# A change to a kernel

A Trainium2 kernel in raw Bass. Each change is traced through the code before it is run; then its result is given, and at the end why.

## The inputs

The reference program's inputs, by name, type and shape:

~~~text
x: float32 [625, 512]
src: int32 [20625]
dst: int32 [20625]
L0_gnn_t0: float32 [1]
L0_gnn_mw1_0: float32 [512, 1024]
L0_gnn_mb1_0: float32 [1024]
L0_gnn_mlg_0: float32 [1024]
L0_gnn_mlb_0: float32 [1024]
L0_gnn_mw2_0: float32 [1024, 512]
L0_gnn_mb2_0: float32 [512]
L0_gnn_t1: float32 [1]
L0_gnn_mw1_1: float32 [512, 1024]
L0_gnn_mb1_1: float32 [1024]
L0_gnn_mlg_1: float32 [1024]
L0_gnn_mlb_1: float32 [1024]
L0_gnn_mw2_1: float32 [1024, 512]
L0_gnn_mb2_1: float32 [512]
L0_gnn_t2: float32 [1]
L0_gnn_mw1_2: float32 [512, 1024]
L0_gnn_mb1_2: float32 [1024]
L0_gnn_mlg_2: float32 [1024]
L0_gnn_mlb_2: float32 [1024]
L0_gnn_mw2_2: float32 [1024, 512]
L0_gnn_mb2_2: float32 [512]
L0_gnn_lng_1: float32 [512]
L0_gnn_lnb_1: float32 [512]
L0_gnn_lng_2: float32 [512]
L0_gnn_lnb_2: float32 [512]
L0_gnn_cw: float32 [1536, 512]
L0_gnn_cb: float32 [512]
L0_mix_Wq: float32 [512, 512]
L0_mix_bq: float32 [512]
L0_mix_Wk: float32 [512, 512]
L0_mix_bk: float32 [512]
L0_mix_Wv: float32 [512, 512]
L0_mix_bv: float32 [512]
L0_mix_Wp: float32 [512, 512]
L0_mix_bp: float32 [512]
L0_mix_gamma_q: float32 [1]
L0_mix_beta_q: float32 [1]
L0_mix_gamma_k: float32 [1]
L0_mix_beta_k: float32 [1]
L0_mix_qG1: float32 [64, 64]
L0_mix_qG2: float32 [64, 64]
L0_mix_kG1: float32 [64, 64]
L0_mix_kG2: float32 [64, 64]
L0_ffn_router_w: float32 [64, 512]
L0_ffn_bias: float32 [64]
L0_ffn_shared_w_gate: float32 [2, 256, 512]
L0_ffn_shared_w_up: float32 [2, 256, 512]
L0_ffn_shared_w_down: float32 [2, 512, 256]
L0_ffn_w_gate: float32 [64, 256, 512]
L0_ffn_w_up: float32 [64, 256, 512]
L0_ffn_w_down: float32 [64, 512, 256]
~~~

## The kernel

This version passes the check below. Parts that the changes do not touch are left out, as marked.

~~~python
from contextlib import ExitStack
import concourse.bass as bass
from concourse import mybir
F32 = mybir.dt.float32
F32R = mybir.dt.float32r
BF16 = mybir.dt.bfloat16
F16 = mybir.dt.float16
I32 = mybir.dt.int32
ACT = mybir.ActivationFunctionType
ALU = mybir.AluOpType
AX = mybir.AxisListType
RMAX = bass.bass_isa.ReduceOp.max
N = 625
T = 125
NT = N // T
D = 512
H = 1024
P = 128
KD = D // P
# ... lines 20 to 33 left out
E = 64
F = 256
TOPK = 6
CAP = int(N * TOPK * 2.0 / E)
# ... lines 38 to 45 left out
NSH = 2 * NT
# ... lines 47 to 51 left out
FT_BANK = [1, 1, 1, 0, 1]
SD_BANK = [7, 4]
RT_BANK = [5, 0, 5, 0, 5]
COL_LG, COL_LB, COL_BQ, COL_BK, COL_S = 0, 24, 48, 52, 56
def gps_kernel(nc, x, src, dst, cols, rows, w1, w2, cw, wmix, gmix, router, rbias, shared, experts, out):
    xn2 = nc.dram_tensor("xn2_scratch", (N, D), F32, kind="Internal").ap()
    yrow = nc.dram_tensor("yrow_scratch", (N * WIDE, D), F32, kind="Internal").ap()
    with ExitStack() as ctx:
# ... lines 60 to 69 left out
        def cut(o, n):
            return slice(o, o + n)
        sems = {}
        def S(name):
            if name not in sems:
                sems[name] = ctx.enter_context(nc.semaphore(name))
            return sems[name]
        RG_WORDS = 5008 + 8192 + 4096 + 10240 + 6250
        rg_at = base[0]
        RG = sb("split_operands", [P, RG_WORDS], F32R)
        o_xt, o_w1, o_cw, o_e, o_at = 0, 5008, 13200, 17296, 27536
        def rg(o, *dims, p=P):
            n = 1
            for q in dims:
                n *= q
            v = RG[0:p, o:o + n]
            if len(dims) == 2:
                v = v.rearrange("p (a b) -> p a b", a=dims[0])
            if len(dims) == 3:
                v = v.rearrange("p (a b c) -> p a b c", a=dims[0], b=dims[1])
            return v
        def pair(o, *dims, p=P):
            n = 1
            for q in dims:
                n *= q
            return rg(o, *dims, p=p), rg(o + n, *dims, p=p)
        XT = pair(o_xt, KD, TP)
        HT = [pair(o_xt + 1000 * i, 4 * T) for i in range(2)]
        RT = [pair(o_xt + 2000, 8 * T), pair(o_e + 8192, 8 * T)]
        XI = pair(o_xt + 4000, 4 * T)
        XI = [XI, XI, XI, HT[1], XI]
        W1 = pair(o_w1, KD, H)
        CW = pair(o_cw, KD, D)
        W2 = pair(o_e, KH, D)
        EX = pair(o_e, NT, D, p=T)
        EM = pair(o_e + 5120, NT, D, p=T)
        AT_hi = rg(o_at, NT, N, p=T)
        AT_lo = rg(o_at + 3125, NT, N, p=T)
        REST = rg(o_at + 3125, N, p=PICKED)
        SEL_rest = rg(o_at + 3752, NT, PICKED, p=T)
        WMA, WMB = pair(o_cw, KD, D), pair(o_at, KD, D)
        VV = pair(o_e, NT, KD * 130, p=T)
        KT = pair(o_e + 5200, KD, TP)
        QT = KT
        PK = pair(o_w1, NT, D, p=T)
        PQ = pair(o_e, KD, TP)
        OT = pair(o_w1, KD, TP)
# ... lines 117 to 122 stand in the diff
        ST = pair(o_at + 5256, 2 * T)
        ring_at = [17296, 17296 + WE, 17296 + 2 * WE, 5008, 5008 + WE, 17296 + 3 * WE]
        RING = [sb(f"expert_weights{r}", [P, WE], F32, at=rg_at + 4 * o) for r, o in enumerate(ring_at)]
        GU_lo = [sb(f"gate_up_lo{r}", [P, WA], F32R, at=rg_at + 4 * o) for r, o in enumerate(ring_at)]
        GU_hi = [rg(o_xt + WA * i, WA) for i in range(2)]
        XO = sb("x_out", [T, NT, D], F32)
        XC = sb("x_cur", [T, NT, D], F32)
        fg_at = base[0]
        FG = sb("work", [P, 13312], F32)
        def fg(o, *dims, p=P):
            n = 1
            for q in dims:
                n *= q
            v = FG[0:p, o:o + n]
            if len(dims) == 2:
                v = v.rearrange("p (a b) -> p a b", a=dims[0])
            if len(dims) == 3:
                v = v.rearrange("p (a b c) -> p a b c", a=dims[0], b=dims[1])
            return v
        HN = fg(0, NT, D, p=T)
        STG = [fg(2560 + 2048 * i, 2048) for i in range(2)]
        BC1_all = fg(6656, H)
        BC2_all, BCG_all, BCB_all = [fg(7680 + 512 * i, D) for i in range(3)]
        BC1, BC2, BCG, BCB = [v[0:T] for v in (BC1_all, BC2_all, BCG_all, BCB_all)]
        YY = [fg(9216 + 1024 * i, H, p=T) for i in range(2)]
        RR = fg(11264, 8 * T)
        EE = [fg(11264 + 512 * i, D, p=T) for i in range(2)]
        EE_first = [fg(9728 + 1024 * i, D, p=T) for i in range(2)]
        EP = [fg(12288 + 512 * i, D, p=T) for i in range(2)]
        LN = fg(12288, D, p=T)
        LN2 = fg(12800, D, p=T)
        DEN = [LN, LN2]
        MT = [fg(9216 + 1024 * i, 512) for i in range(2)]
        MT2 = [fg(9728 + 1024 * i, 512) for i in range(2)]
        MT3 = [fg(11264 + 512 * i, 512) for i in range(2)]
        PREP = sb("adjacency_prep", [P, 2154], F32, at=rg_at + 4 * (o_at + 4096))
        iota_i = PREP[0:T, 0:N + 1].bitcast(I32)
        gidx_i = PREP[0:1, cut(626, 2 * CH)].rearrange("p (a b) -> p a b", a=2).bitcast(I32)
        gidx = PREP[0:1, cut(956, 2 * CH)].rearrange("p (a b) -> p a b", a=2)
        member = PREP[0:T, cut(1286, 2 * CH)].bitcast(BF16)
        message_z = PREP[0:T, cut(1616, D)]
        los, his = [fg(2560 + 700 * i, NT - 1, CH, p=1) for i in range(2)]
        gsteps = fg(3960, NT, NG, p=1)
        srcf, dst_neg = [fg(4130 + 2 * CH * i, 2 * CH, p=T) for i in range(2)]
        iota_h = FG[0:T, 4790:4790 + 313].bitcast(F16)
        steps = FG[0:T, 5104:5104 + 313].bitcast(F16)
        one_hot_src = FG[0:T, 6656:6656 + G * 313].bitcast(BF16).rearrange("p (g n) -> p g n", g=G)
        step_dst = FG[0:T, 8224:8224 + G * 63].bitcast(BF16).rearrange("p (g n) -> p g n", g=G)
        srci = fg(8544, CH, p=T).bitcast(I32)
        dsti = fg(8712, CH, p=T).bitcast(I32)
        adj = FG[0:T, cut(9216, 2 * N)].rearrange("p (i s n) -> p i s n", i=2, s=NT)
        cum = [fg(o, NT, T + 1, p=T) for o in (5418, 10466)]
        zero_b = FG[0:T, 8880:9136].bitcast(BF16)
# ... lines 176 to 181 stand in the diff
        GATK = fg(12320, NT, TOPK, p=T)
        PICK = fg(4096, NT, E, p=T)
        SIL = [fg(7720 + 256 * i, F, p=P) for i in range(2)]
        HG = [fg(8232 + 256 * i, F, p=P) for i in range(2)]
        HTF = [fg(8744 + 256 * i, 2 * CAP) for i in range(2)]
        before_tile = FG[0:T, 8544:8544 + 63].bitcast(BF16)
        SELP = sb("selected", [T, PICKED * NT], F32R, at=fg_at + 4 * 8608)
        SEL_first = SELP[:].rearrange("p (s r) -> p s r", s=NT)
        many = FG[0:T, 8860:8863].bitcast(BF16)
        degree, degree_tile = [fg(8864 + 6 * i, NT, p=T) for i in range(2)]
        slot = fg(11096, PICKED, p=T)
        slot_i = fg(11160, PICKED, p=T).bitcast(I32)
        ESP = sb("selected_rows", [PICKED, 2 * D], F32R, at=fg_at + 4 * 10240)
        ES = ESP[:].rearrange("p (a n) -> p a n", a=2)
        XEP = sb("expert_x", [P, 4 * KD * CAP], F32R, at=fg_at + 4 * 5632)
        XE = [[XEP[:, cut(KD * CAP * (2 * i + part), KD * CAP)] for part in range(2)] for i in range(2)]
        XG = [fg((10216, 2048)[i // 4] + 512 * (i % 4), D, p=CAP) for i in range(AHEAD)]
        OS = [fg(0 + 512 * i, D, p=CAP) for i in range(4)]
        YL = [rg(o, NT, D, p=T).bitcast(F32) for o in (11152, 11152 + NT * D, 29584)] + [XC] + [
            rg(ring_at[r], NT, D, p=T).bitcast(F32) for r in (4, 5)]
        ident = sb("ident", [P, P], F32)
        colp = sb("colp", [P, NW], F32)
        gb = sb("gb", [P, 8], F32)
        mhalf = sb("mhalf", [T, NT], F32)
        tiny = sb("tiny", [T, 1], F32)
        zero_c = sb("zero_c", [T, 1], F32)
        one_c = sb("one_c", [T, 1], F32)
        stats = sb("stats", [T, NT, 2, 6], F32)
        mv = sb("mv", [T, NT, 2], F32)
        rstd = sb("rstd", [T, NT], F32)
        st_m = sb("st_m", [T, 2, 6], F32)
        mv_m = sb("mv_m", [T, 4], F32)
        st_o = sb("st_o", [T, 1, 6], F32)
        mv_o = sb("mv_o", [T, 4], F32)
        zmx = sb("zmx", [T, NT + 3], F32)
        lohi = sb("lohi", [1, 3, NT], F32)
        lohi_i = sb("lohi_i", [1, 3, NT], I32)
        ones_b = sb("ones_b", [T, P], BF16)
        tok_i = sb("tok_i", [CAP, E], I32)
        row_i = sb("row_i", [CAP, E], I32)
        RBC_all = sb("router_bias", [P, E], F32)
# ... lines 223 to 228 left out
        ps = ctx.enter_context(nc.psum_tensor("ps", [P, 8, 512], F32))
        pe, dve, act, pool, sp = nc.tensor, nc.vector, nc.scalar, nc.gpsimd, nc.sync
        def f(ap):
            return ap.bitcast(F32)
# ... lines 233 to 293 left out
        for L in range(NL):
# ... lines 295 to 312 left out
        def split_hi(name):
# ... lines 314 to 318 left out
            act.activation(plan[i][2][0], staged(i), ACT.Copy).then_inc(S("weight_hi"), 1)
        def split_lo(name, q):
            i = order[name]
            q.wait_ge(S("weight_hi"), i + 1)
            if i:
                q.wait_ge(S("weight_lo"), i)
            q.tensor_tensor(plan[i][2][1], staged(i), f(plan[i][2][0]), ALU.subtract).then_inc(S("weight_lo"), 1)
# ... lines 326 to 355 left out
        def _(eng):
# ... lines 357 to 407 left out
            sp.dma_start(RW[:], router.rearrange("(k p) n -> p k n", p=P)).then_inc(S("rw_in"), 16)
            load("sg0")
            load("sd0")
            def store_x(t):
                sp.wait_ge(S("fin_norm"), t + 1)
# ... lines 413 to 419 left out
            weights_of = [experts[e] for e in range(E)]
            def load_gate_up(e):
                if e >= RINGS:
                    sp.wait_ge(S("gu_ps"), NSH + e - RINGS + 1)
# ... lines 424 to 428 left out
            for e in range(RINGS):
# ... lines 430 to 434 left out
                if e == RINGS - 1:
                    sp.wait_ge(S("gu_ps"), NSH)
                load_gate_up(e)
                load_down(e)
            for e in range(RINGS, E):
# ... lines 440 to 443 left out
            for e in range(E - TOPK - 3, E - TOPK):
                scattered(e)
            for k in range(TOPK):
                scattered(E - TOPK + k)
# ... lines 448 to 458 left out
        def _(eng):
# ... lines 460 to 475 left out
            for t in range(NT):
                for part in range(2):
                    last = pool.memset(f(VV[part][:, t, :]).rearrange("p (c n) -> p c n", c=KD)[:, :, 0:130:129], 1.0 - part)
# ... lines 479 to 504 left out
            for j in range(NT):
                pool.wait_ge(S("adj_sb"), j + 1)
                g1(pool.tensor_tensor(degree_tile if j else degree, cum[j % 2][:, :, T], cum[j % 2][:, :, 0], ALU.subtract))
                pool.sem_inc(S("degree"), 1)
# ... lines 509 to 579 left out
            for n in range(1, NSH - 2):
# ... lines 581 to 598 left out
            shared_add(NSH - 2)
            shared_add(NSH - 1)
            for e in range(E):
                scatter(e)
                if e + AHEAD < E:
                    gather(e + AHEAD)
        @block.scalar
        def _(eng):
# ... lines 607 to 609 left out
            def tr_hi(t):
                act.wait_ge(S("xt_tr"), t + 1)
                act.activation(XT[0][:, :, cut(t * T, T)], ps[:, t % 2, 0:KD * T].rearrange("p (k n) -> p k n", k=KD),
                               ACT.Copy).then_inc(S("xt_hi"), 1)
            def v_hi(t):
                act.wait_ge(S("v_sb"), t + 1)
                act.activation(values(VV[0], t), by_pair(MT[t % 2]), ACT.Copy).then_inc(S("v_hi"), 1)
# ... lines 617 to 643 left out
            def proj_hi(u):
# ... lines 645 to 649 left out
                act.activation(KT[0][:, c, cut(n0, nn)], MT2[u % 2][:, 0:nn], ACT.Copy).then_inc(S("kt_hi"), 1)
# ... lines 651 to 653 left out
            def pk_scale(t):
# ... lines 655 to 657 left out
                act.activation(by_pair(MT[t % 2]), phi_k_banks(t)[:, :, 0, :], ACT.Copy, scale=0.125).then_inc(S("pk_a"), 1)
            def pk_square(t):
                act.wait_ge(S("pk_ab"), t + 1)
                a1(act.activation(MT3[t % 2][0:T, :], MT3[t % 2][0:T, :], ACT.Square))
                act.activation(PK[0][:, t, :], MT3[t % 2][0:T, :], ACT.Copy).then_inc(S("pk_hi"), 1)
            def pq_scale(u):
# ... lines 664 to 667 left out
                act.activation(MT[u % 2][:, 0:nn], ps[:, 2 + u % 2, 0:nn], ACT.Copy, scale=0.125).then_inc(S("pk_a"), 1)
            def pq_square(u):
# ... lines 670 to 673 left out
                act.activation(PQ[0][:, c, cut(n0, nn)], MT3[u % 2][:, 0:nn], ACT.Copy).then_inc(S("pk_hi"), 1)
# ... lines 675 to 701 left out
            for h in range(2):
                last = act.activation(kv_block(KV[0], h), kv_part(h), ACT.Copy)
# ... lines 704 to 717 left out
            def attn_hi(t):
                act.wait_ge(S("xt_tr"), NT + t + 1)
                act.activation(OT[0][:, :, cut(t * T, T)], ps[:, t % 2, 0:KD * T].rearrange("p (k n) -> p k n", k=KD),
                               ACT.Copy).then_inc(S("xt_hi"), 1)
# ... lines 722 to 727 left out
            def weighted_hi(L, s):
                act.wait_ge(S("em"), NT * L + s + 1)
                act.activation(EM[0][:, s, :], EP[s % 2], ACT.Copy).then_inc(S("em_hi"), 1)
            def exponential_hi(L, s):
                act.wait_ge(S("exp"), NT * L + s + 1)
                act.activation(EX[0][:, s, :], exp_at(L, s), ACT.Copy).then_inc(S("e_hi"), 1)
            def adj_copy(j):
# ... lines 735 to 738 left out
                act.activation(cum[j % 2][:, 0:4, :], ps[0:T, 2 * (j % 2), 0:4 * (T + 1)].rearrange("p (s n) -> p s n", s=4),
                               ACT.Copy, scale=0.5)
                act.activation(cum[j % 2][:, 4, :], ps[0:T, 2 * (j % 2) + 1, 0:T + 1], ACT.Copy, scale=0.5).then_inc(S("adj_sb"), 1)
            def adj_to_hi(j):
                act.wait_ge(S("adj_diff"), j + 1)
                act.activation(AT_hi[:, :, cut(j * T, T)], adj[:, j % 2, :, :], ACT.Copy).then_inc(S("adj_hi"), 1)
# ... lines 745 to 778 left out
            for L in range(NL):
# ... lines 780 to 792 left out
                for i in range(2):
                    last = act.activation(ES[:, i, :], ps[0:PICKED, 4 + i, :], ACT.Copy)
                last.then_inc(S("picked"), 1)
                if not L:
                    act.wait_ge(S("rest_ps"), 1)
                    for h, (n0, nn) in enumerate(REST_HALVES):
                        last = act.activation(REST[:, cut(n0 + h, nn - h)], ps[0:PICKED, 6 + h, h:nn], ACT.Copy)
                    last.then_inc(S("rest"), 1)
                    act.activation(SEL_rest, f(SEL_first), ACT.Copy).then_inc(S("rest"), 1)
# ... lines 802 to 808 left out
                def h_hi(i):
                    act.wait_ge(S("h_tr"), NT * L + i + 1)
                    act.activation(HT[i % 2][0], ps[:, 4, 0:4 * T], ACT.Copy).then_inc(S("ht_hi"), 1)
# ... lines 812 to 824 left out
                def r_hi(i):
                    n = NT * L + i
                    if i >= 2:
                        act.wait_ge(S("w2_ps"), n - 1)
                    elif L:
                        act.wait_ge(S("w2_ps"), NT * L)
                    for h in range(2):
                        act.wait_ge(S("relu"), 2 * n + h + 1)
                        act.activation(RT[i % 2][0][:, cut(500 * h, 500)], RR[:, cut(500 * h, 500)], ACT.Copy).then_inc(S("r_hi"), 1)
                def xi_hi(i):
                    act.wait_ge(S("x_tr"), NT * L + i + 1)
                    act.activation(XI[i][0], ps[:, 6, 0:4 * T], ACT.Copy).then_inc(S("xi_hi"), 1)
                denominator(0)
                denominator(1)
                split_hi(f"cw_{L}")
                denominator(2)
                h_hi(0)
                denominator(3)
                h_hi(1)
                denominator(4)
                split_hi(f"w2_{L}0")
                split_hi(f"w2_{L}1")
                h_hi(2)
                y_norm(0)
                h_hi(3)
                for i in range(NT):
                    if i == 1:
                        h_hi(4)
                    relu(i, 0)
                    if i == 2 or i == 3:
                        xi_hi(i - 2)
                    relu(i, 1)
                    r_hi(i)
                    if i + 1 < NT:
                        y_norm(i + 1)
                if L < NL - 1:
                    for i in range(2, NT):
                        xi_hi(i)
            def fin_hi(t):
# ... lines 864 to 877 stand in the diff
                    act.wait_ge(S("hg"), n - 1)
                act.activation(SIL[n % 2][0:T, :], ps[0:T, 2 + n % 2, 0:F], ACT.Silu).then_inc(S("silu"), 1)
            def shared_hi(n):
                act.wait_ge(S("ht_ps"), n + 1)
                act.activation(ST[0], ps[:, 6, 0:2 * T], ACT.Copy).then_inc(S("s_t_hi"), 1)
            def shared_out(n):
                act.wait_ge(S("shared_ps"), n + 1)
                if n >= 2:
                    act.wait_ge(S("shared_add"), n - 1)
                act.activation(SHO[n % 2], ps[0:T, SD_BANK[n % 2], :], ACT.Copy, scale=0.5).then_inc(S("shared_sb"), 1)
            def gate_up_hi(e):
                act.wait_ge(S(f"load_in{e % RINGS}"), 16 * (e // RINGS) + 16)
                if e >= 2:
                    act.wait_ge(S("gu_ps"), NSH + e - 1)
                act.activation(GU_hi[e % 2], RING[e % RINGS][:, 0:WA], ACT.Copy).then_inc(S("weight_hi"), 1)
            def xe_hi(e):
                act.wait_ge(S("xe_ps"), e + 1)
                act.wait_ge(S("gu_ps"), NSH + e - 1)
                act.activation(XE[e % 2][0], ps[:, e % 2, 0:KD * CAP], ACT.Copy).then_inc(S("xe_hi"), 1)
            def silu(e):
                act.wait_ge(S("gu_ps"), NSH + e + 1)
                act.wait_ge(S("hg"), NSH + e - 1)
                act.activation(SIL[e % 2][0:CAP, :], ps[0:CAP, 2 + e % 2, 0:F], ACT.Silu).then_inc(S("silu"), 1)
            def scale(e):
                act.wait_ge(S("o_ps"), e + 1)
                if e == 2:
                    act.wait_ge(S("shared_add"), NSH)
                if e >= 4:
                    act.wait_ge(S(f"y_out{e % 4}"), 16 * (e // 4))
# ... lines 907 to 913 stand in the diff
            shared_silu(1)
            for v, b, n in ((KEYT[:, 0:4 * T], 1, 4), (KEYT[:, 4 * T:N], 0, 1)):
                act.wait_ge(S("key_ps"), NT)
                act.activation(v, ps[0:E, b, 0:n * T], ACT.Copy, scale=-1.0).then_inc(S("key_sb"), 1)
            shared_hi(1)
            shared_out(0)
            for n in range(2, NSH):
                shared_silu(n)
                shared_hi(n)
                shared_out(n - 1)
                if n in (5, 7):
                    gate_up_hi(n // 7)
            shared_out(NSH - 1)
            act.wait_ge(S("log_max"), NT)
            for t in range(NT):
                last = act.activation(LOG[:, t, :], LOG[:, t, :], ACT.Exp, bias=rsm[:, 0, cut(t, 1)], accum_out=rsm[:, 1, cut(t, 1)])
            last.then_inc(S("log_exp"), 1)
            xe_hi(0)
            xe_hi(1)
            for e in range(E):
                silu(e)
                if e + 2 < E:
                    gate_up_hi(e + 2)
                if e >= 1:
                    scale(e - 1)
                if e + 2 < E:
                    xe_hi(e + 2)
            scale(E - 1)
        @block.vector
        def _(eng):
            def row_var(t):
                v1(dve.bn_stats(stats[:, t, 0, :], XO[:, t, :]))
                v1(dve.bn_aggr(mv[:, t, :], stats[:, t, 0, :]))
                dve.tensor_scalar(mv[:, t, 1:2], mv[:, t, 1:2], 1e-5, None, ALU.add).then_inc(S("in_var"), 1)
            def row_norm(t):
                dve.wait_ge(S("in_rstd"), max(t, 1))
                dve.tensor_scalar(XC[:, t, :], XO[:, t, :], mv[:, t, 0:1], rstd[:, cut(t, 1)],
                                  ALU.subtract, ALU.mult).then_inc(S("in_norm"), 1)
            def tr_lo(t):
                dve.wait_ge(S("xt_hi"), t + 1)
                dve.tensor_tensor(XT[1][:, :, cut(t * T, T)], ps[:, t % 2, 0:KD * T].rearrange("p (k n) -> p k n", k=KD),
                                  f(XT[0][:, :, cut(t * T, T)]), ALU.subtract).then_inc(S("xt_lo"), 1)
# ... lines 956 to 972 left out
            dve.sem_inc(S("one_hot_free"), G)
# ... lines 974 to 990 left out
            split_lo("wv0", dve)
            split_lo("wv1", dve)
# ... lines 993 to 1006 left out
            split_lo("wk0", dve)
# ... lines 1008 to 1013 left out
            split_lo("wk1", dve)
            v_sum(3)
            v_low(2)
            split_lo("g", dve)
# ... lines 1018 to 1050 left out
            split_lo("wq", dve)
# ... lines 1052 to 1066 left out
            split_lo("wp", dve)
# ... lines 1068 to 1140 left out
            for t in range(NT + 1):
                if t < NT:
# ... lines 1143 to 1153 left out
                    dve.sem_inc(S("attn"), 1)
                if t == 0:
                    pq_low(7)
                if t >= 1:
                    dve.wait_ge(S("xt_hi"), NT + t)
                    dve.tensor_tensor(OT[1][:, :, cut((t - 1) * T, T)], ps[:, (t - 1) % 2, 0:KD * T].rearrange("p (k n) -> p k n", k=KD),
                                      f(OT[0][:, :, cut((t - 1) * T, T)]), ALU.subtract).then_inc(S("xt_lo"), 1)
# ... lines 1161 to 1203 left out
            def cw_add(L, t):
                dve.wait_ge(S("cw_ps"), NT * L + t + 1)
                dve.tensor_tensor(XO[:, t, :], XO[:, t, :], ps[0:T, CW_BANK[t], :], ALU.add).then_inc(S("cw_add"), 1)
# ... lines 1207 to 1214 left out
            for L in range(NL):
# ... lines 1216 to 1218 left out
                for s in range(0 if L else 2, NT + 1):
                    if s == 3:
                        if L:
                            cw_add(L - 1, NT - 2)
# ... lines 1223 to 1232 left out
                if L:
                    cw_add(L - 1, NT - 1)
# ... lines 1235 to 1266 left out
                def x_new(t):
# ... lines 1268 to 1272 left out
                    dve.sem_inc(S("x_next"), 1)
# ... lines 1274 to 1279 left out
                def fin_stats(t):
                    dve.wait_ge(S("cw_add"), NT * (NL - 1) + t + 1)
                    v1(dve.bn_stats(stats[:, t, 0, :], XO[:, t, :]))
                    v1(dve.bn_aggr(mv[:, t, :], stats[:, t, 0, :]))
                    dve.tensor_scalar(mv[:, t, 1:2], mv[:, t, 1:2], 1e-5, None, ALU.add).then_inc(S("fin_var"), 1)
                def fin_norm(t):
                    dve.wait_ge(S("fin_rstd"), t + 1)
                    dve.tensor_scalar(XC[:, t, :], XO[:, t, :], mv[:, t, 0:1], rstd[:, cut(t, 1)],
                                      ALU.subtract, ALU.mult).then_inc(S("fin_norm"), 1)
# ... lines 1289 to 1295 left out
                dve.wait_ge(S("rows_in"), 32 + 64 * L)
                y_half(0, 0)
                y_half(0, 1)
                h_lo(2)
                y_half(1, 0)
                y_half(1, 1)
                h_lo(3)
                r_lo(0, 0)
                y_half(2, 0)
                r_lo(0, 1)
                y_half(2, 1)
                h_lo(4)
                r_lo(1, 0)
                r_lo(1, 1)
                for i in range(2):
                    x_stats(i)
                    x_new(i)
                    if i:
                        cw_add(L, i - 1)
                    y_half(i + 3, 0)
                    y_half(i + 3, 1)
                    if i and L == NL - 1:
                        fin_stats(0)
                    r_lo(i + 2, 0)
                    if i and L == NL - 1:
                        fin_norm(0)
                    xi_lo(L, i)
                    r_lo(i + 2, 1)
                x_stats(2)
                x_new(2)
                cw_add(L, 1)
                if L == NL - 1:
                    break
                r_lo(4, 0)
                r_lo(4, 1)
                for i in range(3, NT):
                    x_stats(i)
                    xi_lo(L, i - 1)
# ... lines 1334 to 1340 stand in the diff
                dve.wait_ge(S("router_ps"), t + 1)
                v1(dve.tensor_tensor(LOG[:, t, :], ps[0:T, RT_BANK[t], 0:E], RBC, ALU.add))
                v1(dve.max(r8[:, t, :], LOG[:, t, :]))
                dve.tensor_scalar(rsm[:, 0, cut(t, 1)], r8[:, t, 0:1], -1.0, None, ALU.mult).then_inc(S("log_max"), 1)
                v1(dve.memset(r8[:, t, TOPK:8], 3.0e38))
                v1(dve.match_replace(MRP[:, t, :], r8[:, t, :], LOG[:, t, :], -3.0e38))
                v1(dve.tensor_scalar(MSK[:, t, :], MRP[:, t, :], -3.0e38, -1.0 / WIDE, ALU.is_equal, ALU.mult))
                v1(dve.tensor_tensor_scan(KRK[:, t, :], ones_e, MSK[:, t, :], 0.0, ALU.mult, ALU.add))
                dve.scalar_tensor_tensor(out=KEY[:, t, :], in0=KRK[:, t, :], scalar=nid[:, cut(t, 1)], in1=MSK[:, t, :],
                                         op0=ALU.add, op1=ALU.mult).then_inc(S("key"), 1)
            def shared_lo(n):
                dve.wait_ge(S("s_t_hi"), n + 1)
                dve.tensor_tensor(ST[1], ps[:, 6, 0:2 * T], f(ST[0]), ALU.subtract).then_inc(S("s_t_lo"), 1)
            def shared_mul(n):
                dve.wait_ge(S("silu"), n + 1)
                if n >= 2:
                    dve.wait_ge(S("ht_ps"), n - 1)
                dve.tensor_tensor(HG[n % 2][0:T, :], ps[0:T, 2 + n % 2, F:2 * F], SIL[n % 2][0:T, :], ALU.mult).then_inc(S("hg"), 1)
            def take_eight(r):
                v1(dve.max(TBL[:, cut(8 * r, 8)], KEYT[:, 8 * r:N]))
                if 8 * r + 8 < CAP:
                    v1(dve.match_replace(KEYT[:, 8 * r:N], TBL[:, cut(8 * r, 8)], KEYT[:, 8 * r:N], 0.0))
            L = NL - 1
            fin_stats(1)
            r_lo(4, 0)
            fin_norm(1)
            r_lo(4, 1)
            fin_lo(0)
            x_stats(3)
            xi_lo(L, 2)
            x_new(3)
            fin_lo(1)
            split_lo("sg0", dve)
            x_stats(4)
            xi_lo(L, 3)
            x_new(4)
            dve.memset(ones_e, 1.0)
            dve.wait_ge(S("rbias_in"), 16)
            choose(0)
# ... lines 1380 to 1418 stand in the diff
            def xe_lo(e):
                dve.wait_ge(S("xe_hi"), e + 1)
                dve.tensor_tensor(XE[e % 2][1], ps[:, e % 2, 0:KD * CAP], f(XE[e % 2][0]), ALU.subtract).then_inc(S("xe_lo"), 1)
            def gated(e):
                dve.wait_ge(S("silu"), NSH + e + 1)
                dve.wait_ge(S("ht_ps"), NSH + e - 1)
                dve.tensor_tensor(HG[e % 2][0:CAP, :], ps[0:CAP, 2 + e % 2, F:2 * F], SIL[e % 2][0:CAP, :], ALU.mult).then_inc(S("hg"), 1)
                dve.wait_ge(S("ht_ps"), NSH + e + 1)
                if e >= 2:
                    dve.wait_ge(S("o_ps"), e - 1)
                dve.tensor_copy(HTF[e % 2], ps[:, 4 + e % 2, 0:2 * CAP]).then_inc(S("ht_sb"), 1)
            def gates(step):
                if step == 0:
                    dve.wait_ge(S("log_exp"), 1)
                    v1(dve.tensor_tensor(LOG, LOG, MSK, ALU.mult))
                    v1(dve.tensor_reduce(rsm[:, 2, :], LOG, axis=AX.X, op=ALU.add))
                    v1(dve.scalar_tensor_tensor(out=rsm[:, 3, :], in0=rsm[:, 1, :], scalar=-1e-9 / WIDE, in1=rsm[:, 2, :],
                                                op0=ALU.mult, op1=ALU.add))
                    v1(dve.reciprocal(rsm[:, 3, :], rsm[:, 3, :]))
                elif step == 1:
                    v1(dve.tensor_tensor(LOG, LOG, rsm[:, 3, :].unsqueeze(2).to_broadcast([T, NT, E]), ALU.mult))
                else:
                    k = step - 2
                    v1(dve.scalar_tensor_tensor(out=PICK, in0=KRK, scalar=-(k + 1.0) / WIDE, in1=LOG, op0=ALU.is_equal, op1=ALU.mult))
                    v1(dve.tensor_reduce(GATK[:, :, k], PICK, axis=AX.X, op=ALU.add))
            def loaded(k):
                return 16 * len(range(k % RINGS, E, RINGS))
            def add_rows(k, t):
                return dve.scalar_tensor_tensor(out=XO[:, t, :], in0=YL[k][:, t, :], scalar=GATK[:, t, cut(k, 1)], in1=XO[:, t, :],
                                                op0=ALU.mult, op1=ALU.add)
            def add_choice(k):
                dve.wait_ge(S(f"load_in{k}"), loaded(k) + 32)
                for t in range(NT):
# ... lines 1452 to 1457 stand in the diff
            xe_lo(1)
            for e in range(E):
                gated(e)
                if e + 2 < E:
                    gate_up_lo(e + 2)
                    xe_lo(e + 2)
                if 2 <= e < 4 + TOPK:
                    gates(e - 2)
                if e == E - 2:
                    dve.wait_ge(S("shared_add"), NSH)
                    add_choice(0)
            for k in range(1, TOPK - 1):
                add_choice(k)
            for t in range(NT):
                k = TOPK - 1 + t // 3
                dve.wait_ge(S(f"load_in{k}"), loaded(k) + (64 if t // 3 else 96))
                add_rows(TOPK - 1, t).then_inc(S("y_sum"), 1)
        @block.tensor
        def _(eng):
            def tr_x(t):
                pe.wait_ge(S("in_norm"), t + 1)
                if t >= 2:
                    pe.wait_ge(S("xt_lo"), t - 1)
                for k in range(KD):
                    last = pe.transpose(ps[:, t % 2, cut(k * T, T)], XC[:, t, cut(k * P, P)], ident[0:T, 0:T])
                last.then_inc(S("xt_tr"), 1)
            def values_of(t):
                pe.wait_ge(S("xt_lo"), t + 1)
                if t >= 2:
                    pe.wait_ge(S("v_sb"), t - 1)
                for k in range(KD):
                    if t == 0 and k % 2 == 0:
                        weights(f"wv{k // 2}")
                    last = mm3(ps[0:T, 2 + t % 2, :], sub(XT, A_, k, cut(t * T, T)), sub(WMA, A_, k, A_), k == 0, k == KD - 1)
                    if k == 1 and 2 <= t + 1 < NT:
                        tr_x(t + 1)
                last.then_inc(S("v_ps"), 1)
# ... lines 1495 to 1546 left out
            def attn_transpose(t):
                pe.wait_ge(S("attn"), t + 1)
                if t >= 2:
                    pe.wait_ge(S("xt_lo"), NT + t - 1)
# ... lines 1551 to 1555 left out
            def mix_out(t):
                pe.wait_ge(S("xt_lo"), NT + t + 1)
# ... lines 1558 to 1628 left out
            for L in range(NL):
# ... lines 1630 to 1637 left out
                def pick():
                    if L:
                        pe.wait_ge(S("cw_add"), NT * L - 1)
# ... lines 1641 to 1708 left out
                def times_cw(i):
                    n = NT * L + i
                    pe.wait_ge(S("xi_lo"), n + 1)
                    if n >= 1:
                        pe.wait_ge(S("cw_add"), n if CW_BANK[i] == 7 and i < 4 else n - 1)
# ... lines 1714 to 1736 left out
                if L:
                    pe.wait_ge(S("cw_add"), NT * L)
# ... lines 1739 to 1748 left out
                h_tr(1)
                weights(f"w1_{L}1")
                times_w1(0)
                h_tr(2)
                times_w1(1)
                h_tr(3)
                y_transpose(0)
                times_w1(2)
                h_tr(4)
                y_transpose(1)
                weights(f"w2_{L}1")
                times_w2(0)
                times_w1(3)
                y_transpose(2)
                x_transpose(0)
                times_w2(1)
                times_cw(0)
                times_w1(4)
                y_transpose(3)
                x_transpose(1)
                times_w2(2)
                times_cw(1)
                y_transpose(4)
                if L == NL - 1:
                    break
                times_w2(3)
                x_transpose(2)
                times_w2(4)
                x_transpose(3)
                times_cw(2)
                times_cw(3)
                x_transpose(4)
                times_cw(4)
            def fin_transpose(t):
                pe.wait_ge(S("fin_norm"), t + 1)
                if t == 0:
                    pe.wait_ge(S("y_sb"), 2 * NT * NL)
                elif t == 3:
# ... lines 1787 to 1797 stand in the diff
                elif t == 1:
                    pe.wait_ge(S("w2_sb"), NT * NL)
# ... lines 1800 to 1815 stand in the diff
                    last = mm3(ps[0:T, 2 + n % 2, :], sub(XF, A_, k, cut(t * T, T)), sub(SG[s], A_, k, A_), k == 0, k == KD - 1)
                last.then_inc(S("gu_ps"), 1)
            def shared_transpose(n):
                pe.wait_ge(S("hg"), n + 1)
                for k in range(2):
                    last = pe.transpose(ps[:, 6, cut(k * T, T)], HG[n % 2][0:T, cut(k * P, P)], ident[0:T, 0:T])
                last.then_inc(S("ht_ps"), 1)
            def shared_down(n):
                s, t = divmod(n, NT)
                if t == 0:
                    weights(f"sd{s}")
                pe.wait_ge(S("s_t_lo"), n + 1)
                if n >= 2:
                    pe.wait_ge(S("shared_sb"), n - 1)
                else:
                    pe.wait_ge(S("cw_add"), NT * NL)
                for k in range(2):
                    last = mm3(ps[0:T, SD_BANK[n % 2], :], sub(ST, A_, cut(k * T, T)), sub(SD[s], A_, k, A_), k == 0, k == 1)
                last.then_inc(S("shared_ps"), 1)
            def key_transposes():
                pe.wait_ge(S("xt_lo"), 3 * NT)
                for t in range(NT):
                    pe.wait_ge(S("key"), t + 1)
                    pe.transpose(ps[0:E, t // 4 ^ 1, cut(t % 4 * T, T)], KEY[:, t, :], ident[0:T, 0:T]).then_inc(S("key_ps"), 1)
            fin_transpose(0)
            times_w2(3)
            x_transpose(2)
            fin_transpose(1)
            route(0)
            times_w2(4)
            x_transpose(3)
            route(1)
            times_cw(2)
            x_transpose(4)
            times_cw(3)
            times_cw(4)
# ... lines 1852 to 1859 stand in the diff
            shared_up(1)
            key_transposes()
            shared_down(0)
# ... lines 1863 to 1872 stand in the diff
                pe.wait_ge(S(f"xg_in{e % AHEAD}"), 16 * (e // AHEAD) + 16)
                if e >= 2:
                    pe.wait_ge(S("xe_lo"), e - 1)
                for k in range(KD):
                    last = pe.transpose(ps[:, e % 2, cut(k * CAP, CAP)], XG[e % AHEAD][:, cut(k * P, P)], ident[0:CAP, 0:CAP])
                last.then_inc(S("xe_ps"), 1)
            def gate_up(e):
                pe.wait_ge(S("weight_lo"), len(plan) + e + 1)
                pe.wait_ge(S("xe_lo"), e + 1)
                pe.wait_ge(S("hg"), NSH + e - 1)
                for k in range(KD):
                    last = mm3(ps[0:CAP, 2 + e % 2, :], sub(XE[e % 2], A_, cut(k * CAP, CAP)),
                               (GU_hi[e % 2][:, cut(512 * k, 512)], GU_lo[e % RINGS][:, cut(512 * k, 512)]), k == 0, k == KD - 1)
                last.then_inc(S("gu_ps"), 1)
            def down(e):
                pe.wait_ge(S(f"load_in{RINGS + e % RINGS}"), 16 * (e // RINGS) + 16)
                pe.wait_ge(S("ht_sb"), e + 1)
                if e >= 2:
                    pe.wait_ge(S("scaled"), e - 1)
                for k in range(2):
                    last = pe.matmul(ps[0:CAP, 6 + e % 2, :], HTF[e % 2][:, cut(k * CAP, CAP)], RING[e % RINGS][:, cut(WA + 512 * k, 512)],
                                     start=(k == 0), stop=(k == 1))
                last.then_inc(S("o_ps"), 1)
            def transpose_h(e):
                pe.wait_ge(S("hg"), NSH + e + 1)
                if e >= 2:
                    pe.wait_ge(S("ht_sb"), e - 1)
                for k in range(2):
                    last = pe.transpose(ps[:, 4 + e % 2, cut(k * CAP, CAP)], HG[e % 2][0:CAP, cut(k * P, P)], ident[0:CAP, 0:CAP])
                last.then_inc(S("ht_ps"), 1)
            pe.wait_ge(S("key_sb"), 2)
            pe.wait_ge(S("shared_sb"), NSH)
            transpose_x(0)
            transpose_x(1)
            for e in range(E):
                gate_up(e)
                if e >= 1:
                    down(e - 1)
                transpose_h(e)
                if e + 2 < E:
                    transpose_x(e + 2)
            down(E - 1)
# ... lines 1915 to 1932 left out
    for L in range(1, NL):
# ... lines 1934 to 1953 left out
~~~

## The check

Each version is built for the chip and then run in the instruction-level simulator with its race detector on. The run must end, and the outputs must be finite and agree with the reference within bounds. A version can fail by a data race, a semaphore race, a deadlock, NaN or inf, wrong values, a read of memory that it has not written, or a refusal by the build. The simulator fills memory that was never written with NaN and refuses most reads of bytes that still belong to an earlier tile.

## Change 1, to the kernel above

~~~diff
--- before.py
+++ after.py
@@ -117,6 +117,7 @@
         KV = pair(o_w1 + 5120, KD, 256)
         GM = pair(o_w1 + 7168, 4, P)
         XF = pair(o_at, KD, N)
+        XF_BUFFER = [0, 1, 2, 0, 1]
         RW = sb("router_weights", [P, KD, E], F32, at=rg_at + 4 * (o_at + 5000))
         SG = [pair(o_w1 + 6144 * s, KD, 2 * F) for s in range(2)]
         SD = [pair(o_w1 + 6144 * s + 4096, 2, D) for s in range(2)]
@@ -176,6 +177,7 @@
         MRP, KEY = [fg(320 * i, NT, E, p=T) for i in range(2)]
         ones_e = fg(640, E, p=T)
         SHO = [fg(1024 + 512 * i, D, p=T) for i in range(2)]
+        XFULL = [fg(o, KD, T) for o in (6656, 7156, 2048)]
         KEYT = fg(5632, N, p=E)
         TBL = fg(6272, 120, p=E)
         LOG, MSK, KRK = [fg(9240 + 320 * i, NT, E, p=T) for i in range(3)]
@@ -864,14 +866,22 @@
                 act.wait_ge(S("xt_tr"), 2 * NT + t + 1)
                 act.activation(XF[0][:, :, cut(t * T, T)], ps[:, FT_BANK[t], 0:KD * T].rearrange("p (k n) -> p k n", k=KD),
                                ACT.Copy).then_inc(S("xt_hi"), 1)
+            def fin_full(t):
+                if t >= 3:
+                    act.wait_ge(S("router_ps"), t - 2)
+                act.activation(XFULL[XF_BUFFER[t]], ps[:, FT_BANK[t], 0:KD * T].rearrange("p (k n) -> p k n", k=KD),
+                               ACT.Copy).then_inc(S("xf_full"), 1)
             fin_hi(0)
+            fin_full(0)
             split_hi("sg0")
             xi_hi(2)
             fin_hi(1)
+            fin_full(1)
             split_hi("sd0")
             for i in range(3, NT):
                 xi_hi(i)
             fin_hi(2)
+            fin_full(2)
             def shared_silu(n):
                 act.wait_ge(S("gu_ps"), n + 1)
                 if n >= 2:
@@ -907,7 +917,9 @@
                 act.activation(OS[e % 4], ps[0:CAP, 6 + e % 2, 0:D], ACT.Copy).then_inc(S("scaled"), 1)
             shared_silu(0)
             fin_hi(3)
+            fin_full(3)
             fin_hi(4)
+            fin_full(4)
             shared_hi(0)
             split_hi("sg1")
             split_hi("sd1")
@@ -1334,7 +1346,7 @@
                     x_new(i)
                 cw_add(L, 2)
             def fin_lo(t):
-                dve.wait_ge(S("xt_hi"), 2 * NT + t + 1)
+                dve.wait_ge(S("xf_full"), t + 1)
                 dve.tensor_tensor(XF[1][:, :, cut(t * T, T)], ps[:, FT_BANK[t], 0:KD * T].rearrange("p (k n) -> p k n", k=KD),
                                   f(XF[0][:, :, cut(t * T, T)]), ALU.subtract).then_inc(S("xt_lo"), 1)
             def choose(t):
@@ -1380,39 +1392,38 @@
             xi_lo(L, 4)
             cw_add(L, 2)
             fin_stats(2)
-            split_lo("sd0", dve)
+            cw_add(L, 3)
+            fin_norm(2)
+            fin_stats(3)
             choose(1)
-            fin_norm(2)
-            cw_add(L, 3)
-            fin_stats(3)
             cw_add(L, 4)
             fin_norm(3)
             fin_stats(4)
             fin_lo(2)
             fin_norm(4)
             shared_mul(0)
+            choose(2)
             fin_lo(3)
             fin_lo(4)
-            choose(2)
             choose(3)
             choose(4)
+            split_lo("sd0", dve)
             shared_lo(0)
             shared_mul(1)
             dve.wait_ge(S("key_sb"), 2)
-            taken = 0
-            for n in range(1, NSH - 1):
-                for part in range(2):
-                    if part:
-                        shared_lo(n)
-                    if taken < 15:
-                        take_eight(taken)
-                        taken += 1
-                        if taken == 15:
-                            dve.sem_inc(S("table_sb"), 1)
+            rounds = iter(range(15))
+            take_eight(next(rounds))
+            for n in range(1, NSH - 2):
+                take_eight(next(rounds))
+                shared_lo(n)
+                take_eight(next(rounds))
+                if n == NSH - 3:
+                    dve.sem_inc(S("table_sb"), 1)
                 shared_mul(n + 1)
             dve.wait_ge(S("table_ps"), 1)
             dve.tensor_scalar(tok_i[:], ps[0:CAP, 5, 0:E], -float(WIDE), FIRST, ALU.mult, ALU.add)
             dve.tensor_scalar(row_i[:], ps[0:CAP, 5, 0:E], -float(WIDE * WIDE), FIRST * WIDE, ALU.mult, ALU.add).then_inc(S("tables"), 1)
+            shared_lo(NSH - 2)
             def gate_up_lo(e):
                 dve.wait_ge(S("weight_hi"), len(plan) + e + 1)
                 dve.tensor_tensor(GU_lo[e % RINGS][:], RING[e % RINGS][:, 0:WA], f(GU_hi[e % 2]), ALU.subtract).then_inc(S("weight_lo"), 1)
@@ -1452,6 +1463,7 @@
                     last = add_rows(k, t)
                 v1(last)
             gate_up_lo(0)
+            shared_mul(NSH - 1)
             shared_lo(NSH - 1)
             gate_up_lo(1)
             xe_lo(0)
@@ -1787,11 +1799,14 @@
                     pe.wait_ge(S("log_max"), 2)
                 else:
                     pe.wait_ge(S("xt_lo"), 2 * NT + min(t, 3))
+                    pe.wait_ge(S("xf_full"), min(t, 3))
                 for k in range(KD):
                     last = pe.transpose(ps[:, FT_BANK[t], cut(k * T, T)], XC[:, t, cut(k * P, P)], ident[0:T, 0:T])
                 last.then_inc(S("xt_tr"), 1)
             def route(t):
-                pe.wait_ge(S("xt_lo"), 2 * NT + t + 1)
+                pe.wait_ge(S("xf_full"), t + 1)
+                if t == 3:
+                    pe.wait_ge(S("xt_lo"), 2 * NT + t + 1)
                 if t == 0:
                     pe.wait_ge(S("rw_in"), 48)
                     pe.wait_ge(S("w2_sb"), NT * NL - 1)
@@ -1800,16 +1815,15 @@
                 elif t != 3:
                     pe.wait_ge(S("log_max"), t - 1)
                 for k in range(KD):
-                    for part in range(2):
-                        last = pe.matmul(ps[0:T, RT_BANK[t], 0:E], f(XF[part][:, k, cut(t * T, T)]), RW[:, k, :],
-                                         start=(k == 0 and part == 0), stop=(k == KD - 1 and part == 1))
+                    last = pe.matmul(ps[0:T, RT_BANK[t], 0:E], XFULL[XF_BUFFER[t]][:, k, :], RW[:, k, :],
+                                     start=k == 0, stop=k == KD - 1)
                 last.then_inc(S("router_ps"), 1)
             def shared_up(n):
                 s, t = divmod(n, NT)
                 if t == 0:
                     weights(f"sg{s}")
-                if n == 0:
-                    pe.wait_ge(S("xt_lo"), 2 * NT + 1)
+                if n < NT:
+                    pe.wait_ge(S("xt_lo"), 2 * NT + n + 1)
                 if n >= 2:
                     pe.wait_ge(S("hg"), n - 1)
                 for k in range(KD):
@@ -1852,8 +1866,8 @@
             fin_transpose(2)
             shared_up(0)
             fin_transpose(3)
+            route(2)
             fin_transpose(4)
-            route(2)
             shared_transpose(0)
             route(3)
             route(4)
@@ -1863,10 +1877,10 @@
             shared_transpose(1)
             for n in range(2, NSH):
                 shared_up(n)
-                if n == NSH - 1:
+                shared_down(n - 1)
+                if n == NSH - 2:
                     pe.wait_ge(S("table_sb"), 1)
                     pe.transpose(ps[0:CAP, 5, 0:E], TBL[:, 0:CAP], ident[0:E, 0:E]).then_inc(S("table_ps"), 1)
-                shared_down(n - 1)
                 shared_transpose(n)
             shared_down(NSH - 1)
             def transpose_x(e):
~~~

### Trace

**Step 1. The hunks.**
- Names: `XF_BUFFER = [0, 1, 2, 0, 1]`; `XFULL` in FG at words 6656, 7156 and 2048, 500 words each.
- ACT: new `fin_full(t)` after each `fin_hi(t)`, incrementing new semaphore `xf_full`.
- DVE: `fin_lo` waits on `xf_full`. `cw_add(L, 3)`, `fin_norm(2)`, `fin_stats(3)`, `choose(1)`, `choose(2)` and `split_lo("sd0")` move. The `take_eight` loop is rewritten; `shared_lo(8)` follows the tables and `shared_mul(9)` follows `gate_up_lo(0)`.
- PE: `fin_transpose` also waits on `xf_full`; `route` reads `XFULL` with four matmuls; `shared_up` waits per tile; `route(2)` precedes `fin_transpose(4)`; the table transpose moves to n = 8, after `shared_down(7)`.

**Step 2. XFULL extents.** The buffers are 6656..7156, 7156..7656 and 2048..2548. TBL ends at 6392, SIL starts at 7720, SHO ends at 2048 and STG[0] starts at 2560, so none is touched. Overlaps remain with BC1 (6656..7680), `one_hot_src` (from 6656), HN[:, 4] (2048..2560), XEP (CAP = 117, 5632..7504) and XG[4] (2048..2560, if AHEAD exceeds 4).

**Step 3. Earlier owners.** Is BC1 still read when `fin_full(0)` writes? That write follows `fin_hi(0)`, which needs `fin_transpose(0)`, and that waits on `fin_norm` and on `y_sb` at 2*NT*NL. `fin_norm(0)` is behind `y_half(4, 1)` on DVE. The bodies reading BC1 are left out, but its y work precedes this point. HN[:, 4]: `fin_full(2)` needs `fin_norm(2)`, which DVE issues after `x_new(4)`, and ACT itself has passed `h_hi(4)`. Both starts are ordered.

**Step 4. Later owners.** `xe_hi(0)` waits on `xe_ps` 1, and `transpose_x(0)` follows all `route` calls on PE, whose matmuls complete in program order. Gathers into XG need the tables; `tables` follows `table_ps`, again behind every route. XEP and the gathers into XG arrive late enough.

**Step 5. Buffer reuse.** `fin_full(3)` writes buffer 0 after `router_ps` >= 1, so `route(0)` has read it. `fin_full(4)` writes buffer 1 after `router_ps` >= 2. Buffer 2 is written once. `route(t)` waits `xf_full` >= t+1. Writer and reader agree: ACT writes fp32 from PSUM, PE reads fp32 SBUF, and `start=k == 0` opens each group. Dropping the hi/lo sum leaves the same value, unrounded.

**Step 6. Banks.** FT_BANK is 1,1,1,0,1. The Trainium skill's PSUM page makes two engines on one bank and quadrant an error, even for two reads. `fin_lo(t)` on DVE waits `xf_full` t+1, so both ACT reads are over. `fin_transpose(1)`, `(2)` and `(4)` wait `xt_lo` and `xf_full` at 1, 2 and 3, covering bank 1. `fin_transpose(3)` uses bank 0 and waits `log_max` 2, after `choose(1)` read it. `route(3)` also writes bank 0: its `xt_lo` >= 2NT+4 implies `fin_lo(3)` and hence `fin_full(3)`. `route(2)` and `route(4)` write bank 5 after `log_max` 1 and 3. Key transposes wait `xt_lo` 3NT before bank 1, and the bank 0 one waits `key` 5.
Did `route(0)` lose something with `xt_lo` removed? It still waits `w2_sb` NT*NL-1 and `route(1)` waits NT*NL; the incrementer is left out, yet those waits are unchanged and so is the `y_sb` wait before both. No lost edge appears in print.

**Step 7. Cycle through the router section.** DVE: `cw_add(3)` needs `times_cw(3)`, whose `cw_add` wait is met by `cw_add(1)`; its input needs `xi_hi(3)`, ahead of `fin_hi(2)` on ACT. Then `fin_norm(2)`, `fin_stats(3)`; `choose(1)` needs `route(1)`, which PE runs before `times_cw(2)`. `cw_add(4)`, `fin_norm(3)`, `fin_stats(4)`; `fin_lo(2)` needs `xf_full` 3, reachable after `fin_transpose(2)`. `fin_norm(4)`, then `shared_mul(0)` needs `shared_silu(0)`, and `shared_up(0)` needs only `xt_lo` 2NT+1 and sg0. `choose(2)` needs `route(2)`, now before `fin_transpose(4)`, itself after `fin_transpose(3)`, whose needs (`fin_norm` 4, `log_max` 2) are met. `fin_lo(3)` and `fin_lo(4)` follow; `route(4)` gets `log_max` 3 from the earlier `choose(2)`. No cycle.

**Step 8. `split_lo("sd0")` moved late.** Does KEYT now overwrite its staging? sd0 is 2*D = 1024 words. In STG[1] it covers 4608..5632 and KEYT starts at 5632; in STG[0] it is lower still. No overlap. The parity and `load` waits are left out. `shared_down(0)` needs sd0 only after `key_transposes`. ACT's `split_hi("sd1")` may need sd0's slot free, but DVE reaches `split_lo("sd0")` after `choose(4)`, which does not depend on sd1. `shared_mul(1)`, needing `silu` 2 beyond those splits, comes after it.

**Step 9. Shared up waits.** `shared_up(0)` waits 2NT+1, `shared_up(1)` 2NT+2, `shared_up(4)` 3NT; for n >= 5 the whole XF is already known. This replaces the waits `route` formerly gave.

**Step 10. Rounds.** NSH = 10. One round, then n = 1..7 with two each: 1 + 14 = 15, all rounds taken, none over. `table_sb` fires at n = 7. `shared_mul` runs 2..8 there, `shared_lo` 1..7, then 8; then mul 9 and lo 9: each once, in order. Each `take_eight` uses v1 for its own chain.

**Step 11. Tail.** PE n = 8: `shared_up(8)` needs `hg` 7; `shared_down(7)` needs `s_t_lo` 8 from `shared_lo(7)`; the table transpose needs `table_sb` 1, issued just after it on DVE; `shared_transpose(8)` needs `hg` 9, issued before DVE blocks on `table_ps`. DVE then writes the tables and runs `shared_lo(8)` (`s_t_hi` 9, from `ht_ps` 9). PE n = 9: `shared_up(9)` has `hg` 8, `shared_down(8)` has `s_t_lo` 9. `shared_transpose(9)` needs `shared_mul(9)`, which is behind `gate_up_lo(0)`; that needs `gate_up_hi(0)`, run by ACT at n = 5 on `load_in0`. Its load waits are partly left out, but only ring 5 shows `gu_ps` NSH, and `shared_up(9)` precedes the blocked transpose. `ST` stays safe: `shared_down(n-1)` still precedes `shared_transpose(n)`, which gates `shared_hi(n)`. Bank 5 has no other user then.

**Step 12. Expert entry.** `gate_up(0)` waits `hg` 9, covering `shared_mul(8)` in bank 2; `gate_up(1)` waits 10, covering `shared_mul(9)` in bank 3. `silu(0)` and `silu(1)` wait the same counts for SIL. Pool's `shared_add(8)` and `(9)` follow its loop, and `shared_out(9)` needs only `shared_add` 8, reached in the loop ending at n = 7.

**Step 13. Weighing.** No fault follows from the printed lines. The riskiest new access is `fin_full` writing into BC1 and HN words; `fin_hi`'s wait on `xt_tr`, fed by `fin_norm`, closes it, and `act.wait_ge(S("router_ps"), t - 2)` closes reuse. Hidden readers of BC1 and hidden staging waits leave some doubt. The forecast is a pass.

Verdict before the run: it passes the check (chance of passing: 86 in 100).

### Result

The version passed the check. It also gave the right result on a Trainium2 chip.

## Why change 1 passed

A near version failed with a data race:

~~~text
PsumBankConflict: PSUM bank conflict (core 0): DVE READ(ps) and the earlier Activation READ(ps) both use PSUM bank 1, partitions 0-31, and nothing orders them: the earlier instruction is Activation instruction #565 and engine DVE is only synchronized with Activation instructions through #564.
Prior Instruction I-2530 : ACT Activation out=[dt.float32@work_65_set+6656:[[13312, 128], [1, 500]]] in=[dt.float32@ps_set+512:[[4096, 128], [1, 500]], 0, 1, 0] func=ActivationFunctionType.Copy  update:S[xf_full]++1
[cut]
~~~

From that version to this one:

~~~diff
--- before.py
+++ after.py
@@ -1347,5 +1347,5 @@
                 cw_add(L, 2)
             def fin_lo(t):
-                dve.wait_ge(S("xt_hi"), 2 * NT + t + 1)
+                dve.wait_ge(S("xf_full"), t + 1)
                 dve.tensor_tensor(XF[1][:, :, cut(t * T, T)], ps[:, FT_BANK[t], 0:KD * T].rearrange("p (k n) -> p k n", k=KD),
                                   f(XF[0][:, :, cut(t * T, T)]), ALU.subtract).then_inc(S("xt_lo"), 1)
~~~

The new `fin_full(t)` makes ACT read PSUM bank `FT_BANK[t]` a second time, right after `fin_hi(t)`. DVE reads the same bank in `fin_lo(t)`. The easiest break was therefore two readers of one bank, and `dve.wait_ge(S("xf_full"), t + 1)` prevents it. `xf_full` is incremented by the second ACT read itself, and ACT is a strict FIFO, so `XF[0]` from `fin_hi(t)` is ready too.

The near version waited on `xt_hi`, which `fin_hi(t)` raises. Its message says DVE was synchronized with Activation only through #564 (likely `fin_hi(0)`), while #565 still read bank 1. The output at work+6656 with `ps_set+512` identifies #565 as `fin_full(0)`, since buffer 0's other user, tile 3, reads bank 0. The DVE partner is not printed; it is likely `fin_lo(0)`.

The rule comes from the message and from the Trainium skill's PSUM page: reads by two engines of one bank and quadrant must be ordered.

PE overwrites are held off by `xt_lo` and `xf_full` for tiles 1, 2 and 4, and by `log_max` 2 for tile 3. XFULL reuse is held by `act.wait_ge(S("router_ps"), t - 2)`.

The trace in hindsight. The forecast was right. Step 6 decided it: it names the rule that even two reads conflict, and closes it with `fin_lo(t)` waiting for `xf_full` t+1. Step 13 ranks the writes into BC1 and HN words as riskiest, while the near run shows the double bank read was the sharper edge. Steps 3, 4, 8, 11 and 12 rest partly on left-out lines: the readers of BC1 and HN, the gather waits on Pool, the staging waits, the ring loads, and the loop body that brings `shared_add` to 8. The result settles these doubts for the checked run: no race, hang or wrong value came from them, and the chip run gave the right result.

To carry over. When an engine gains a second read of a PSUM bank, check that every other engine using that bank and quadrant is ordered after the last read, for instance by a wait on a semaphore raised by that read or on one that implies it, even if the other engine only reads and its data was ready earlier.
